# A change to a kernel

A Trainium2 kernel in Tile for eight cores. Each change is traced through the code before it is run; then its result is given, and at the end why.

## The inputs

From the reference program:

~~~python
kernel_name = 'mk_adj_preln_d2_adj_r2_31dd20'
~~~

The reference program's inputs, by name, type and shape, before any split over the cores:

~~~text
x: bfloat16 [5120, 64]
adj: bfloat16 [5120, 5120]
L0_gnn_W_u: bfloat16 [64, 64]
L0_gnn_diag_u: bfloat16 [2048]
L0_gnn_par_u: bfloat16 [2]
L0_gnn_W_i: bfloat16 [64, 64]
L0_gnn_diag_i: bfloat16 [3072]
L0_gnn_par_i: bfloat16 [2]
L0_gnn_ln_gamma: bfloat16 [64]
L0_gnn_ln_beta: bfloat16 [64]
L1_gnn_weight: bfloat16 [4, 64, 64]
L1_gnn_bias: bfloat16 [64]
~~~

## The kernel

This version passes the check below.

~~~python
from concourse import bass, mybir
from concourse.masks import make_identity
F32 = mybir.dt.float32
BF16 = mybir.dt.bfloat16
AF = mybir.ActivationFunctionType
ALU = mybir.AluOpType
ET = mybir.EngineType
EPS = 1e-5
GROUPS = [list(range(8))]
ROWS8 = ("core_a", "core_b", "hbm")
def input_shard_spec():
    return {"adj": (ROWS8, None), "x": (ROWS8, None)}
def kernel(tc, ins, outs):
    nc = tc.nc
    adj, x, out = ins["adj"], ins["x"], outs[0]
    with (
        tc.sbuf_pool(name="sb", bufs=1) as sb,
        tc.sbuf_pool(name="wk", bufs=3) as wk,
        tc.psum_pool(name="ps", bufs=1) as ps,
    ):
        def bank(k, shape, dt=F32):
            return ps.tile(shape, dt, name=f"bank{k}", tag=f"b{k}")
        trecv = [sb.tile([128, 8, 64], BF16, name=f"trecv{q}") for q in range(5)]
        tfull = [sb.tile([128, 8, 64], BF16, name=f"tfull{q}") for q in range(5)]
        zf = [[sb.tile([128, 8, 64], BF16, name=f"zf{s}_{i}") for i in range(5)] for s in range(3)]
        of = [sb.tile([32, 8, 4, 64], BF16, name=f"of{r}") for r in range(5)]
        shared = [t[:] for t in trecv + tfull + zf[0] + zf[1] + zf[2] + of]
        idb = sb.tile([128, 128], BF16, name="idb")
        x_sb = sb.tile([128, 5, 64], BF16, name="x_sb")
        wui = sb.tile([128, 64], BF16, name="wui")
        dcat = sb.tile([40, 128], BF16, name="dcat")
        par = sb.tile([128, 2, 2], BF16, name="par")
        gam = sb.tile([128, 64], BF16, name="gam")
        bet = sb.tile([128, 64], BF16, name="bet")
        bia = sb.tile([128, 64], BF16, name="bia")
        wl = sb.tile([64, 4, 64], BF16, name="wl")
        w1 = ins["L1_gnn_weight"]
        nat = [[sb.tile([128, 1024], BF16, name=f"nat{q}_{i}")[:] for i in range(5)] for q in range(5)]
        loads = []
        def load(q, i):
            dma = nc.sync.dma_start(out=nat[q][i], in_=adj[i * 128:(i + 1) * 128, q * 1024:(q + 1) * 1024])
            if len(loads) >= 4:
                info = mybir.DependencyInfo(mybir.DependencyClass.Sync, mybir.DependencyReason.DATA)
                tc.add_manual_dep(dma.ins, loads[-4].ins.name, info, reason="short queue of loads")
            loads.append(dma)
        with tc.manual_schedule(engines={ET.SP, ET.Activation, ET.DVE, ET.Pool}):
            warm = sb.tile([128, 512], BF16, name="warm")
            nc.vector.memset(warm[:], 0.0)
            eps = sb.tile([128, 1], F32, name="eps")
            nc.vector.memset(eps[:], EPS)
            kind = sb.tile([128, 40], BF16, name="kind")
            nc.vector.memset(kind[:], 0.0)
            nc.vector.memset(kind[0:64, 0:16], 1.0)
            nc.vector.memset(kind[64:128, 16:40], 1.0)
            cv = nc.vector.partition_id()
            early = sb.tile([128, 1], BF16, name="early")
            nc.vector.tensor_copy(out=early[:], in_=warm[:, bass.ds(cv, 1)])
            nc.gpsimd.dma_start(out=dcat[0:16, :], in_=ins["L0_gnn_diag_u"][:].rearrange("(m p) -> m p", p=128))
            nc.gpsimd.dma_start(out=dcat[16:40, :], in_=ins["L0_gnn_diag_i"][:].rearrange("(m p) -> m p", p=128))
            make_identity(nc, idb[:])
            root = sb.tile([128, 1], F32, name="root")
            nc.scalar.activation(root[:], eps[:], AF.Sqrt)
            nc.sync.dma_start(out=x_sb[:], in_=x[:, :].rearrange("(i p) f -> p i f", p=128))
            load(0, 0)
            load(0, 1)
            nc.sync.dma_start(out=wui[0:64, :], in_=ins["L0_gnn_W_u"][:, :])
            nc.sync.dma_start(out=wui[64:128, :], in_=ins["L0_gnn_W_i"][:, :])
            load(0, 2)
            nc.sync.dma_start(out=par[:, 0, :], in_=ins["L0_gnn_par_u"][:].partition_broadcast(128))
            load(0, 3)
            nc.sync.dma_start(out=par[:, 1, :], in_=ins["L0_gnn_par_i"][:].partition_broadcast(128))
            load(0, 4)
            for q in range(1, 5):
                for i in range(5):
                    load(q, i)
            nc.sync.dma_start(out=bet[:], in_=ins["L0_gnn_ln_beta"][:].partition_broadcast(128))
            nc.sync.dma_start(out=gam[:], in_=ins["L0_gnn_ln_gamma"][:].partition_broadcast(128))
            nc.sync.dma_start(out=wl[:], in_=w1.rearrange("k i o -> i k o"))
            nc.sync.dma_start(out=bia[:], in_=ins["L1_gnn_bias"][:].partition_broadcast(128))
        with (
            tc.collective(replica_groups=GROUPS, shared_outs=shared, sems=20) as cc,
            tc.manual_schedule(engines={ET.PE, ET.DVE, ET.Activation}),
        ):
            sems = iter(cc.sems)
            def sender(dsts):
                s, left, total = next(sems), list(dsts), [0]
                def send(dst, src, **pat):
                    total[0] += cc.remote_dma_broadcast_einops(dst, src, remote_sem=s, **pat)
                    left.pop()
                    if not left:
                        cc.wait_inc(s, total[0], acquire=list(dsts))
                return send
            def senders(tiles, *sizes):
                out, k = [], 0
                for n in sizes:
                    out += [sender([t[:] for t in tiles[k:k + n]])] * n
                    k += n
                return out
            send_t = senders(trecv, 3, 1, 1)
            send_f = senders(tfull, 3, 1, 1)
            send_z = [senders(zf[0], 1, 1, 1, 1, 1), senders(zf[1], 3, 1, 1), senders(zf[2], 3, 1, 1)]
            send_o = senders(of, 2, 2, 1)
            AG = dict(repeat="R p f -> S p R f")
            wp = bank(7, [128, 512])
            for _ in range(7):
                nc.tensor.matmul(wp[:], lhsT=warm[:, 0:128], rhs=warm[:], start=True, stop=True)
            at = {}
            ntr = [0]
            def transposes(k, eng):
                q, r = k // 5, k % 5
                pt = bank(2 + ntr[0] % 3, [128, 8, 128], BF16)
                for d in range(8):
                    nc.tensor.transpose(pt[:, d, :], nat[q][r][:, d * 128:(d + 1) * 128], idb[:])
                t = sb.tile([128, 8, 128], BF16, name=f"at{q}_{r}")
                if eng == "a":
                    nc.scalar.copy(
                        out=t[:].rearrange("p d n -> p (d n)").bitcast(F32),
                        in_=pt[:].rearrange("p d n -> p (d n)").bitcast(F32),
                    )
                else:
                    nc.vector.tensor_copy(out=t[:], in_=pt[:])
                ntr[0] += 1
                at[q, r] = t
            mv = sb.tile([128, 5, 2], F32, name="mv0")
            st = sb.tile([128, 5, 6], F32, name="st0")
            xr = [sb.tile([128, 2, 64], BF16, name=f"xr{i}") for i in range(5)]
            rs = sb.tile([128, 5], F32, name="rs0")
            cf = sb.tile([128, 2], F32, name="cf")
            dc = sb.tile([128, 40], F32, name="dc")
            sc = sb.tile([128, 5], F32, name="sc")
            hbs = [sb.tile([128, 64], BF16, name=f"hb{i}") for i in range(5)]
            et = [sb.tile([128, 64], BF16, name=f"e{i}") for i in range(5)]
            e = [t[:] for t in et]
            TILES = (range(0, 2), range(2, 5))
            hT = [sb.tile([128, len(g), 128], BF16, name=f"hT{k}") for k, g in enumerate(TILES)]
            hTp = [bank(5 + k, [128, len(g), 128], BF16) for k, g in enumerate(TILES)]
            hwp = {}
            def e_center(k):
                for i in TILES[k]:
                    nc.vector.bn_stats(st[:, i, :], x_sb[:, i, :])
                for i in TILES[k]:
                    nc.vector.bn_aggr(mv[:, i, :], st[:, i, :])
                for i in TILES[k]:
                    nc.vector.tensor_scalar(
                        out=xr[i][:], in0=x_sb[:, i, :].unsqueeze(1).to_broadcast([128, 2, 64]), scalar1=mv[:, i, 0:1], scalar2=0.0,
                        op0=ALU.subtract, op1=ALU.max,
                    )
            def e_transpose(k):
                for j, i in enumerate(TILES[k]):
                    nc.tensor.transpose(hTp[k][:, j, :], xr[i][:].rearrange("p a f -> p (a f)"), idb[:])
            def e_mask(k):
                n = len(TILES[k])
                nc.vector.tensor_tensor(
                    out=hT[k][:], in0=hTp[k][:],
                    in1=kind[:, bass.ds(cv * 5 + TILES[k][0], n)].unsqueeze(2).to_broadcast([128, n, 128]),
                    op=ALU.mult,
                )
            def e_weight(k):
                hwp[k] = bank(7 - 2 * k, [128, len(TILES[k]), 64])
                for j in range(len(TILES[k])):
                    nc.tensor.matmul(hwp[k][:, j, :], lhsT=hT[k][:, j, :], rhs=wui[:], start=True, stop=True)
            def e_add(k):
                for j, i in enumerate(TILES[k]):
                    nc.vector.scalar_tensor_tensor(
                        out=e[i], in0=hwp[k][:, j, :], scalar=sc[:, i:i + 1], in1=hbs[i][:],
                        op0=ALU.mult, op1=ALU.add,
                    )
            e_center(0)
            e_transpose(0)
            e_center(1)
            nc.scalar.activation(rs[:], mv[:, :, 1], AF.Sqrt, bias=eps[:], scale=1.0)
            transposes(0, "a")
            e_mask(0)
            nc.vector.reciprocal(rs[:], rs[:])
            dT = bank(7, [128, 40], BF16)
            nc.tensor.transpose(dT[:], dcat[:], idb[0:40, 0:40])
            dTs = sb.tile([128, 40], F32, name="dTs")
            nc.vector.tensor_copy(out=dTs[:], in_=dT[:])
            e_transpose(1)
            e_mask(1)
            for i in range(5):
                nc.gpsimd.tensor_tensor(
                    out=hbs[i][:], in0=xr[i][:, 0, :], in1=rs[:, i:i + 1].to_broadcast([128, 64]), op=ALU.mult
                )
            nc.vector.tensor_tensor(out=cf[:], in0=par[:, :, 0], in1=par[:, :, 1], op=ALU.mult)
            for j, m in enumerate((slice(0, 16), slice(16, 40))):
                nc.vector.tensor_scalar(
                    out=dc[:, m], in0=dTs[:, m], scalar1=cf[:, j:j + 1], scalar2=None, op0=ALU.mult
                )
            nc.vector.tensor_tensor(out=sc[:], in0=dc[:, bass.ds(cv * 5, 5)], in1=rs[:], op=ALU.mult)
            transposes(1, "a")
            e_weight(0)
            transposes(2, "a")
            e_weight(1)
            e_add(0)
            e_add(1)
            transposes(3, "a")
            base = sb.tile([128, 5, 64], F32, name="base")
            gamn = sb.tile([128, 64], F32, name="gamn")
            wst = sb.tile([64, 4, 64], BF16, name="wst")
            def norm_constants():
                nc.vector.scalar_tensor_tensor(
                    out=base[:], in0=base[:], scalar=-1.0, in1=bet[:].unsqueeze(1).to_broadcast([128, 5, 64]),
                    op0=ALU.mult, op1=ALU.subtract,
                )
                nc.scalar.activation(gamn[:], gam[:], AF.Copy, scale=-1.0)
            def cheb_constants():
                nc.scalar.activation(wst[:, 0, :], wl[:, 3, :], AF.Copy, scale=-4.0)
                nc.scalar.activation(wst[:, 1, :], wl[:, 2, :], AF.Copy, scale=-2.0)
                nc.vector.scalar_tensor_tensor(
                    out=wst[:, 2, :], in0=wl[:, 3, :], scalar=3.0, in1=wl[:, 1, :], op0=ALU.mult, op1=ALU.subtract
                )
                nc.vector.tensor_tensor(out=wst[:, 3, :], in0=wl[:, 2, :], in1=wl[:, 0, :], op=ALU.subtract)
            tps = {}
            def tpart(k):
                q, r = k // 5, k % 5
                if r == 0:
                    tps[q] = bank(q % 2, [128, 8, 64])
                for d in range(8):
                    nc.tensor.matmul(
                        tps[q][:, d, :], lhsT=nat[q][r][:, d * 128:(d + 1) * 128], rhs=e[r],
                        start=(r == 0 and d == 0), stop=(r == 4), skip_group_check=True,
                    )
                if r == 4 and q != 3:
                    tsend(q)
            def tsend(q):
                tb = wk.tile([128, 8, 64], BF16, name="tb", tag="tb")
                nc.scalar.copy(out=tb[:], in_=tps[q][:])
                send_t[q](trecv[q][:], tb[:], rearrange="R p S f -> S p R f")
            def tsum(q):
                tm = wk.tile([128, 64], BF16, name="tm", tag="tm")
                with nc.allow_low_precision("sum in fp32, result used as bf16"):
                    nc.vector.tensor_reduce(
                        out=tm[:], in_=trecv[q][:].rearrange("p s f -> p f s"), op=ALU.add, axis=mybir.AxisListType.X
                    )
                send_f[q](tfull[q][:], tm[:], **AG)
            HB = [5, 6, 2, 3, 4]
            hps = {}
            def hcell(q, r):
                if r not in hps:
                    hps[r] = bank(HB[r], [128, 64])
                for d in range(8):
                    nc.tensor.matmul(
                        hps[r][:], lhsT=at[q, r][:, d, :], rhs=tfull[q][:, d, :],
                        start=(q == 0 and d == 0), stop=(q == 4 and d == 7),
                    )
            transposes(4, "a")
            for k in range(5):
                tpart(k)
            for i in range(5):
                nc.gpsimd.tensor_tensor(out=base[:, i, :], in0=x_sb[:, i, :], in1=hbs[i][:], op=ALU.add)
            for k in range(5, 20):
                tpart(k)
                transposes(k, "av"[k % 2])
            tpart(20)
            transposes(20, "a")
            tsend(3)
            tsum(0)
            tpart(21)
            transposes(21, "a")
            tsum(1)
            tpart(22)
            transposes(22, "a")
            tsum(2)
            tpart(23)
            transposes(23, "v")
            tpart(24)
            transposes(24, "a")
            tsum(3)
            for q, r in ((0, 0), (0, 1), (1, 0), (1, 1), (2, 0), (2, 1), (0, 2), (1, 2), (2, 2), (3, 0), (3, 1)):
                hcell(q, r)
            tsum(4)
            norm_constants()
            cheb_constants()
            x1n = [sb.tile([128, 64], F32, name=f"x1n_{r}") for r in range(5)]
            s1s = [sb.tile([128, 64], F32, name=f"s1_{r}") for r in range(5)]
            w0s = [sb.tile([128, 64], BF16, name=f"w0_{r}") for r in range(5)]
            wT = [sb.tile([64, 128], BF16, name=f"wT{r}") for r in range(5)]
            ps3 = [sb.tile([128, 64], BF16, name=f"p3_{r}") for r in range(5)]
            gs = [sb.tile([128, 3, 64], F32, name=f"g{r}") for r in range(5)]
            xb = [sb.tile([128, 64], F32, name=f"xb{r}") for r in range(5)]
            mean_h, rs_h, mean_x, rs_x = {}, {}, {}, {}
            class Norms:
                def __init__(self, name, n):
                    self.st = sb.tile([128, n, 6], F32, name=f"st{name}")
                    self.mv = sb.tile([128, n, 2], F32, name=f"mv{name}")
                    self.rs = sb.tile([128, n], F32, name=f"rs{name}")
                def stats(self, j, src):
                    nc.vector.bn_stats(self.st[:, j, :], src)
                def aggr(self, j):
                    nc.vector.bn_aggr(self.mv[:, j, :], self.st[:, j, :])
                    return self.mv[:, j, 0:1], self.rs[:, j:j + 1]
                def sqrt(self):
                    nc.scalar.activation(self.rs[:], self.mv[:, :, 1], AF.Sqrt, bias=eps[:], scale=1.0)
                def recip(self):
                    nc.vector.reciprocal(self.rs[:], self.rs[:])
            def scaled_h(r):
                nc.vector.scalar_tensor_tensor(
                    out=s1s[r][:], in0=hps[r][:], scalar=mean_h[r], in1=gamn[:], op0=ALU.subtract, op1=ALU.mult
                )
            def minus_x1(r):
                nc.vector.scalar_tensor_tensor(
                    out=x1n[r][:], in0=s1s[r][:], scalar=rs_h[r], in1=base[:, r, :], op0=ALU.mult, op1=ALU.add
                )
            def w_transpose(r):
                pt = bank(7, [64, 128], BF16)
                nc.tensor.transpose(pt[:], w0s[r][:], idb[:])
                nc.scalar.copy(out=wT[r][:].bitcast(F32), in_=pt[:].bitcast(F32))
            def w_weight(r):
                pw = bank(0, [128, 4, 64])
                nc.tensor.matmul(
                    pw[:].rearrange("p k o -> p (k o)"), lhsT=wT[r][:], rhs=wst[:].rearrange("p k o -> p (k o)"),
                    start=True, stop=True,
                )
                nc.scalar.activation(ps3[r][:], pw[:, 0, :], AF.Copy, scale=rs_x[r])
                send_z[0][r](zf[0][r][:], ps3[r][:], **AG)
                nc.scalar.activation(gs[r][:], pw[:, 1:4, :], AF.Copy, scale=rs_x[r])
                nc.gpsimd.tensor_tensor(out=xb[r][:], in0=gs[r][:, 2, :], in1=x1n[r][:], op=ALU.subtract)
                nc.gpsimd.tensor_tensor(out=xb[r][:], in0=xb[r][:], in1=bia[:], op=ALU.add)
            def h_norm(r):
                n = Norms(f"h{r}", 1)
                n.stats(0, hps[r][:])
                mean_h[r], rs_h[r] = n.aggr(0)
                n.sqrt()
                return n
            def step(k):
                n = Norms(f"s{k}", 2 if k < 3 else 1)
                if k < 4:
                    scaled_h(k + 1)
                n.stats(0, x1n[k][:])
                if k < 3:
                    n.stats(1, hps[k + 2][:])
                mean_x[k], rs_x[k] = n.aggr(0)
                if k < 3:
                    mean_h[k + 2], rs_h[k + 2] = n.aggr(1)
                n.sqrt()
                nc.vector.tensor_scalar(
                    out=w0s[k][:], in0=x1n[k][:], scalar1=mean_x[k], scalar2=0.0, op0=ALU.subtract, op1=ALU.min
                )
                if k < 4:
                    minus_x1(k + 1)
                n.recip()
            hcell(4, 0)
            n0 = h_norm(0)
            scaled_h(0)
            hcell(4, 1)
            n1 = h_norm(1)
            n0.recip()
            minus_x1(0)
            n1.recip()
            hcell(3, 2)
            hcell(4, 2)
            step(0)
            for q in range(5):
                hcell(q, 3)
            w_transpose(0)
            step(1)
            hcell(0, 4)
            hcell(1, 4)
            w_weight(0)
            hcell(2, 4)
            hcell(3, 4)
            w_transpose(1)
            hcell(4, 4)
            step(2)
            w_weight(1)
            def block_of(i, c):
                m = 5 * c + i
                return m // 8, m % 8
            BANKS = [[1, 5, 6, 2, 3], [4, 0, 7, 1, 5], [6, 2, 3, 4, 0]]
            acc = [[None] * 5 for _ in range(3)]
            def cell(s, r, i, first, last):
                for k in range(8):
                    q, d = block_of(i, k)
                    nc.tensor.matmul(
                        acc[s][r][:], lhsT=at[q, r][:, d, :], rhs=zf[s][i][:, k, :],
                        start=(first and k == 0), stop=(last and k == 7),
                    )
            def done(s, r):
                if s < 2:
                    v = wk.tile([128, 64], BF16, name="v", tag="v")
                    nc.vector.tensor_tensor(out=v[:], in0=acc[s][r][:], in1=gs[r][:, s, :], op=ALU.add)
                    send_z[s + 1][r](zf[s + 1][r][:], v[:], **AG)
                    return
                o = wk.tile([128, 64], BF16, name="o", tag="o")
                nc.vector.tensor_tensor(out=o[:], in0=acc[2][r][:], in1=xb[r][:], op=ALU.add)
                send_o[r](of[r][:], o[:], repeat="R (p a) f -> S p R a f", sizes={"a": 4})
                for k in {1: (0, 1), 3: (2, 3), 4: (4,)}.get(r, ()):
                    nc.sync.dma_start(
                        out=out[:, :].rearrange("(c i p a) f -> i p c (a f)", i=5, p=32, a=4)[k],
                        in_=of[k][:].rearrange("p c a f -> p c (a f)"),
                    )
            ORDERS = (
                [(r, i) for i in range(2) for r in range(5)] + [(r, 2) for r in range(4)]
                + [(r, i) for i in (3, 4) for r in range(3)] + [(3, 3), (3, 4), (4, 2), (4, 3), (4, 4)],
                [(r, i) for i in range(5) for r in range(3)] + [(r, i) for r in range(3, 5) for i in range(5)],
                [(r, i) for i in range(5) for r in range(2)] + [(r, i) for r in range(2, 5) for i in range(5)],
            )
            beside = {
                2: lambda: w_transpose(2), 3: lambda: step(3), 4: lambda: w_weight(2),
                7: lambda: w_transpose(3), 8: lambda: step(4), 9: lambda: w_weight(3),
                11: lambda: w_transpose(4), 13: lambda: w_weight(4),
            }
            for s, order in enumerate(ORDERS):
                seen = {}
                for n, (r, i) in enumerate(order):
                    if s == 0 and n in beside:
                        beside[n]()
                    if acc[s][r] is None:
                        acc[s][r] = bank(BANKS[s][r], [128, 64])
                    seen[r] = seen.get(r, 0) + 1
                    cell(s, r, i, seen[r] == 1, seen[r] == 5)
                    if seen[r] == 5:
                        done(s, r)
~~~

## The check

Each version is built for the chip and then run in the instruction-level simulator with its race detector on. The run must end, and the outputs must be finite and agree with the reference within bounds. A version can fail by a data race, a semaphore race, a deadlock, NaN or inf, wrong values, a read of memory that it has not written, or a refusal by the build. The simulator fills memory that was never written with NaN and refuses most reads of bytes that still belong to an earlier tile. Tile gives a tile its slot at its first write; tiles of one tag take their slots in the order in which the code first writes them, while other ready work may be reordered; a deadlock over slots is found when the kernel is built.

## Change 1, to the kernel above

~~~diff
--- before.py
+++ after.py
@@ -78,8 +78,8 @@
             nc.sync.dma_start(out=wl[:], in_=w1.rearrange("k i o -> i k o"))
             nc.sync.dma_start(out=bia[:], in_=ins["L1_gnn_bias"][:].partition_broadcast(128))
         with (
-            tc.collective(replica_groups=GROUPS, shared_outs=shared, sems=20) as cc,
-            tc.manual_schedule(engines={ET.PE, ET.DVE, ET.Activation}),
+            tc.collective(replica_groups=GROUPS, shared_outs=shared, sems=22) as cc,
+            tc.manual_schedule(engines={ET.PE, ET.DVE, ET.Activation, ET.Pool}),
         ):
             sems = iter(cc.sems)
             def sender(dsts):
@@ -96,8 +96,8 @@
                     out += [sender([t[:] for t in tiles[k:k + n]])] * n
                     k += n
                 return out
-            send_t = senders(trecv, 3, 1, 1)
-            send_f = senders(tfull, 3, 1, 1)
+            send_t = senders(trecv, 1, 2, 1, 1)
+            send_f = senders(tfull, 1, 2, 1, 1)
             send_z = [senders(zf[0], 1, 1, 1, 1, 1), senders(zf[1], 3, 1, 1), senders(zf[2], 3, 1, 1)]
             send_o = senders(of, 2, 2, 1)
             AG = dict(repeat="R p f -> S p R f")
@@ -221,19 +221,36 @@
                         tps[q][:, d, :], lhsT=nat[q][r][:, d * 128:(d + 1) * 128], rhs=e[r],
                         start=(r == 0 and d == 0), stop=(r == 4), skip_group_check=True,
                     )
-                if r == 4 and q != 3:
-                    tsend(q)
+                if r == 4:
+                    tb[q] = sb.tile([128, 8, 64], BF16, name=f"tb{q}")
+                    if q < 4:
+                        nc.scalar.copy(out=tb[q][:], in_=tps[q][:])
+                        return
+                    halves = [
+                        nc.scalar.copy(out=tb[q][:, 0:4, :], in_=tps[q][:, 0:4, :]),
+                        nc.vector.tensor_copy(out=tb[q][:, 4:8, :], in_=tps[q][:, 4:8, :]),
+                    ]
+                    tc.declare_no_dep(halves[1].ins, halves[0].ins, reason="two halves of one tile")
+            tb = {}
             def tsend(q):
-                tb = wk.tile([128, 8, 64], BF16, name="tb", tag="tb")
-                nc.scalar.copy(out=tb[:], in_=tps[q][:])
-                send_t[q](trecv[q][:], tb[:], rearrange="R p S f -> S p R f")
-            def tsum(q):
-                tm = wk.tile([128, 64], BF16, name="tm", tag="tm")
+                send_t[q](trecv[q][:], tb[q][:], rearrange="R p S f -> S p R f")
+            tms = [sb.tile([128, 64], BF16, name=f"tm{q}") for q in range(5)]
+            def tfsend(q):
+                send_f[q](tfull[q][:], tms[q][:], **AG)
+            def tsum(q, send=True):
                 with nc.allow_low_precision("sum in fp32, result used as bf16"):
                     nc.vector.tensor_reduce(
-                        out=tm[:], in_=trecv[q][:].rearrange("p s f -> p f s"), op=ALU.add, axis=mybir.AxisListType.X
-                    )
-                send_f[q](tfull[q][:], tm[:], **AG)
+                        out=tms[q][:], in_=trecv[q][:].rearrange("p s f -> p f s"), op=ALU.add,
+                        axis=mybir.AxisListType.X,
+                    )
+                if send:
+                    tfsend(q)
+            def tsum_pe(q):
+                pt = bank(7, [128, 64])
+                for d in range(8):
+                    nc.tensor.matmul(pt[:], lhsT=idb[:], rhs=trecv[q][:, d, :], start=d == 0, stop=d == 7)
+                nc.vector.tensor_copy(out=tms[q][:], in_=pt[:])
+                tfsend(q)
             HB = [5, 6, 2, 3, 4]
             hps = {}
             def hcell(q, r):
@@ -249,29 +266,40 @@
                 tpart(k)
             for i in range(5):
                 nc.gpsimd.tensor_tensor(out=base[:, i, :], in0=x_sb[:, i, :], in1=hbs[i][:], op=ALU.add)
+            tsend(0)
             for k in range(5, 20):
                 tpart(k)
                 transposes(k, "av"[k % 2])
+            late = sb.tile([128, 1], BF16, name="late")
+            tsum(0, send=False)
             tpart(20)
             transposes(20, "a")
-            tsend(3)
-            tsum(0)
             tpart(21)
+            nc.gpsimd.tensor_copy(out=late[:], in_=nat[4][1][:, 0:1])
+            for q in range(1, 4):
+                tsend(q)
+            tfsend(0)
             transposes(21, "a")
+            tpart(22)
+            tpart(23)
             tsum(1)
-            tpart(22)
+            tpart(24)
+            tsend(4)
             transposes(22, "a")
             tsum(2)
-            tpart(23)
-            transposes(23, "v")
-            tpart(24)
+            transposes(23, "a")
             transposes(24, "a")
             tsum(3)
-            for q, r in ((0, 0), (0, 1), (1, 0), (1, 1), (2, 0), (2, 1), (0, 2), (1, 2), (2, 2), (3, 0), (3, 1)):
-                hcell(q, r)
-            tsum(4)
+            for r in range(3):
+                hcell(0, r)
             norm_constants()
             cheb_constants()
+            for q in range(1, 3):
+                for r in range(2):
+                    hcell(q, r)
+            tsum_pe(4)
+            for q, r in ((1, 2), (2, 2), (3, 0), (3, 1)):
+                hcell(q, r)
             x1n = [sb.tile([128, 64], F32, name=f"x1n_{r}") for r in range(5)]
             s1s = [sb.tile([128, 64], F32, name=f"s1_{r}") for r in range(5)]
             w0s = [sb.tile([128, 64], BF16, name=f"w0_{r}") for r in range(5)]
@@ -314,15 +342,17 @@
                 )
                 nc.scalar.activation(ps3[r][:], pw[:, 0, :], AF.Copy, scale=rs_x[r])
                 send_z[0][r](zf[0][r][:], ps3[r][:], **AG)
-                nc.scalar.activation(gs[r][:], pw[:, 1:4, :], AF.Copy, scale=rs_x[r])
-                nc.gpsimd.tensor_tensor(out=xb[r][:], in0=gs[r][:, 2, :], in1=x1n[r][:], op=ALU.subtract)
-                nc.gpsimd.tensor_tensor(out=xb[r][:], in0=xb[r][:], in1=bia[:], op=ALU.add)
-            def h_norm(r):
-                n = Norms(f"h{r}", 1)
-                n.stats(0, hps[r][:])
-                mean_h[r], rs_h[r] = n.aggr(0)
-                n.sqrt()
-                return n
+                pws[r] = pw
+            pws = {}
+            def w_rest(r):
+                nc.scalar.activation(gs[r][:], pws[r][:, 1:4, :], AF.Copy, scale=rs_x[r])
+            def rest(r):
+                nc.vector.tensor_tensor(out=xb[r][:], in0=gs[r][:, 2, :], in1=x1n[r][:], op=ALU.subtract)
+                nc.vector.tensor_tensor(out=xb[r][:], in0=xb[r][:], in1=bia[:], op=ALU.add)
+            def second_relu(k):
+                nc.vector.tensor_scalar(
+                    out=w0s[k][:], in0=x1n[k][:], scalar1=mean_x[k], scalar2=0.0, op0=ALU.subtract, op1=ALU.min
+                )
             def step(k):
                 n = Norms(f"s{k}", 2 if k < 3 else 1)
                 if k < 4:
@@ -330,40 +360,57 @@
                 n.stats(0, x1n[k][:])
                 if k < 3:
                     n.stats(1, hps[k + 2][:])
+                if k == 1:
+                    norm[2].recip()
                 mean_x[k], rs_x[k] = n.aggr(0)
                 if k < 3:
                     mean_h[k + 2], rs_h[k + 2] = n.aggr(1)
                 n.sqrt()
-                nc.vector.tensor_scalar(
-                    out=w0s[k][:], in0=x1n[k][:], scalar1=mean_x[k], scalar2=0.0, op0=ALU.subtract, op1=ALU.min
-                )
+                second_relu(k)
                 if k < 4:
                     minus_x1(k + 1)
                 n.recip()
+            norm = [Norms(f"h{r}", 1) for r in range(3)]
+            normx = Norms("x0", 1)
             hcell(4, 0)
-            n0 = h_norm(0)
+            norm[0].stats(0, hps[0][:])
+            mean_h[0], rs_h[0] = norm[0].aggr(0)
+            norm[0].sqrt()
             scaled_h(0)
             hcell(4, 1)
-            n1 = h_norm(1)
-            n0.recip()
+            norm[1].stats(0, hps[1][:])
+            norm[0].recip()
+            mean_h[1], rs_h[1] = norm[1].aggr(0)
+            norm[1].sqrt()
             minus_x1(0)
-            n1.recip()
+            scaled_h(1)
+            normx.stats(0, x1n[0][:])
+            norm[1].recip()
+            mean_x[0], rs_x[0] = normx.aggr(0)
+            normx.sqrt()
+            second_relu(0)
+            minus_x1(1)
             hcell(3, 2)
             hcell(4, 2)
-            step(0)
+            norm[2].stats(0, hps[2][:])
+            normx.recip()
+            mean_h[2], rs_h[2] = norm[2].aggr(0)
+            norm[2].sqrt()
             for q in range(5):
                 hcell(q, 3)
+            hcell(0, 4)
             w_transpose(0)
+            hcell(1, 4)
+            hcell(2, 4)
+            w_weight(0)
+            w_rest(0)
+            hcell(3, 4)
+            hcell(4, 4)
             step(1)
-            hcell(0, 4)
-            hcell(1, 4)
-            w_weight(0)
-            hcell(2, 4)
-            hcell(3, 4)
             w_transpose(1)
-            hcell(4, 4)
+            w_weight(1)
             step(2)
-            w_weight(1)
+            w_rest(1)
             def block_of(i, c):
                 m = 5 * c + i
                 return m // 8, m % 8
@@ -397,15 +444,19 @@
                 [(r, i) for i in range(5) for r in range(2)] + [(r, i) for r in range(2, 5) for i in range(5)],
             )
             beside = {
-                2: lambda: w_transpose(2), 3: lambda: step(3), 4: lambda: w_weight(2),
-                7: lambda: w_transpose(3), 8: lambda: step(4), 9: lambda: w_weight(3),
-                11: lambda: w_transpose(4), 13: lambda: w_weight(4),
+                (0, 2): lambda: w_transpose(2),
+                (0, 4): lambda: (w_weight(2), step(3), w_rest(2)),
+                (0, 7): lambda: w_transpose(3),
+                (0, 9): lambda: (w_weight(3), step(4), w_rest(3)),
+                (0, 11): lambda: w_transpose(4),
+                (0, 13): lambda: (w_weight(4), w_rest(4)),
+                (1, 6): lambda: [rest(r) for r in range(5)],
             }
             for s, order in enumerate(ORDERS):
                 seen = {}
                 for n, (r, i) in enumerate(order):
-                    if s == 0 and n in beside:
-                        beside[n]()
+                    if (s, n) in beside:
+                        beside[s, n]()
                     if acc[s][r] is None:
                         acc[s][r] = bank(BANKS[s][r], [128, 64])
                     seen[r] = seen.get(r, 0) + 1
~~~

### Trace

1. The diff, hunk by hunk.
 - `sems=20` becomes 22; Pool joins the second `manual_schedule`.
 - `send_t` and `send_f` are grouped 1,2,1,1.
 - `tb` and `tm` become per-q `sb` tiles. `tpart` now evacuates `tps[q]`, with q=4 split between ScalarE and VectorE under `tc.declare_no_dep`.
 - `tsum_pe` (bank 7) is new.
 - The send order moves, a Pool copy into `late` is added, and transpose 23 moves to ScalarE.
 - `hcell` order moves.
 - `w_rest` and `rest` are split off; `xb` moves from Pool to VectorE.
 - `step(0)` is unrolled around `norm` and `normx`.
 - `beside` is keyed by (s, n).

2. Semaphores. Each `sender` call takes one from `cc.sems`. `send_t` takes 4, `send_f` 4, `zf[0]` 5, `zf[1]` 3, `zf[2]` 3, `of` 3. The sum is 22, which equals `sems=22`. Each group calls `cc.wait_inc` when `left` empties: q=0 alone, q=1 and 2 together, then 3, then 4. `tsum(1)` comes after both `tsend(1)` and `tsend(2)`, and `hcell(1, 0)` after `tfsend(1)` and `tfsend(2)`. Every group is complete before its first reader in the text.

3. Can the ordered Pool queue stall? Its order is the `hbs` and `base` operations, `tsend(0)`, the `late` copy, `tsend(1..3)`, `tfsend(0)`, `tfsend(1)`, `tsend(4)`, `tfsend(2)`, `tfsend(3)`, `tfsend(4)`, then the z sends and the `send_o` sends. `late` reads `nat[4][1]`, whose load depends only on earlier loads. `tsum(0, send=False)` on VectorE needs `trecv[0]`, fed by `tb[0]`, which ScalarE copied in `tpart(4)`. `tsum(1)` needs `tb[1]` and `tb[2]`, written in `tpart(9)` and `tpart(14)`. `tsend(4)` needs VectorE's half in `tpart(24)`, behind `tsum(1)`, whose inputs are sent earlier on Pool. All cores run the same order, so each wait points backwards.

4. Banks 0 and 1. Bank 0 holds `tps[0]`, `tps[2]`, `tps[4]`, then each `pw`. The copies now sit at r==4, before `tps[q+2]` starts; `tps[3]` in bank 1 is copied at `tpart(19)`. For `pw`: `w_weight(0)`, `w_rest(0)`; `w_weight(1)`, `step(2)`, `w_rest(1)`; then at n=4, 9 and 13 each `w_weight` is followed by its `w_rest`. No reader of an old `pw` follows the next one's first write. `BANKS[1][1]` is bank 0, first used after n=13 of stage 0. No slot cycle there.

5. Bank 7: `wp`, `dT`, `hwp[0]`, the `pt` of `tsum_pe`, the `w_transpose` tiles, then `acc[1][2]`. `e_add(0)` reads `hwp[0]` last, long before. In `tsum_pe`, the identity times `trecv[4][:, d, :]` accumulates over d=0..7 with `start=d == 0`, so it yields the eight-way sum in [128,64] fp32, copied to `tms[4]`. Values are right.

6. Banks 2 to 6. Transpose k uses bank 2+k%3, so 22, 23, 24 use 3, 4, 2. `hps[2]` opens bank 2 after the ScalarE copy of transpose 24. For r=2 the q order is 0,1,2,3,4; `start` falls on q=0 and `stop` on q=4 in every row. `acc[0][3]` takes bank 2 after `scaled_h(2)` in `step(1)`, and `acc[0][4]` takes bank 3 after `scaled_h(3)` in `step(2)`. `hps[4]` in bank 4 is last read by `scaled_h(4)` in `step(3)` at (0,4); bank 4 is next needed in stage 1. These close.

7. Is any norm used before its reciprocal? `norm[0].recip()` precedes `minus_x1(0)`; `norm[1].recip()` precedes `minus_x1(1)`; `normx.recip()` precedes `w_weight(0)`; `norm[2].recip()` sits in `step(1)` before `minus_x1(2)`. `mean_h[3]` and `mean_h[4]` come from `step(1)` and `step(2)`. `w0s[0]` comes from `second_relu(0)` and `w0s[1]` from `step(1)`, before each transpose.

8. `xb` is written by `rest` at (1,6), after all five `w_rest`, and first read in `done(2, r)`. `gs[r]` is written by n=13 and first read at n=17 or later in `done(0, 0)`. Both inputs and outputs are SBUF, legal on VectorE.

9. Memory growth: five `tb` of 1024 bytes and five `tms` of 128, against three slots of each before, roughly 2.3 KiB. The large arrays sum to about 145 KiB per partition (`nat` and `at` 50 KiB each, shared tiles 45), so space is ample.

10. The split evacuation. `tps[4]` is [128, 8, 64] fp32, which is 512 words, exactly one 2 KiB bank (bank 0), on all four quadrants. ScalarE reads columns 0..255 of it and VectorE columns 256..511. Question: what keeps the two apart? Both wait for the same last matmul of `tpart(24)`. Ahead on ScalarE is the copy of transpose 21; ahead on VectorE is `tsum(1)`, which waits for remote data. Neither queue waits on the other's half.

11. Their SBUF outputs `tb[4][:, 0:4, :]` and `tb[4][:, 4:8, :]` are disjoint bytes. The remaining relation is the shared bank, which Tile would serialize for a pair of engines in one tensor. `tc.declare_no_dep(halves[1].ins, halves[0].ins, ...)` names exactly that pair and removes the edge. The Trainium skill's PSUM page states that two engines in one bank and quadrant collide, ScalarE read against VectorE read included and at disjoint columns, and that readers then get wrong data. No semaphore, data edge or third instruction orders them.

12. Does chance separate them? VectorE may arrive late if `tsum(1)` is slow, but that is timing, not order. With `trecv[1]` and `trecv[2]` already in, both copies start on the same matmul completion.

13. Weighing: semaphore counts, slots, norms, `tsum_pe` and queue order all close. The one open place is the unordered pair of reads in bank 0, a bank conflict on every build of this code. The doubt is whether the detector counts two reads as a conflict; the chip rule does. The forecast is a bank conflict reported as a race.

Verdict before the run: it fails with a data race (chance of passing: 40 in 100).

### Result

The version failed with a data race.

~~~text
concourse.bass_interp.WorkerRaceCondition: Worker process crashed during simulation: 1 (exit code 1), 2 (exit code 1), 3 (exit code 1), 5 (exit code 1), 6 (exit code 1), 7 (exit code 1)
Worker 1 raised bass_rust.PsumBankConflict: PSUM bank conflict (core 0): DVE READ(bank0_720) and the earlier Activation READ(bank0_720) both use PSUM bank 6, partitions 0-31, and nothing orders them: the earlier instruction is Activation instruction #21 and engine DVE is only synchronized with Activation instructions through #17. Two engines may not access one 2048-byte PSUM bank within the same 32-partition quadrant at the same time, reads included and whether or not their bytes overlap (here partitions 0-127 on Activation and 0-127 on DVE): the bank is one single-ported RAM per partition and [cut]
Prior Instruction I-794 : ACT TensorCopy wait:S[PE_88]>=394 out=[dt.bfloat16@tb4_793_set:[[512, 128], [1, 256]]] in=[dt.float32@bank0_720_set:[[512, 128], [1, 256]]]  update:S[Activation_88]++1 layer=timed_kernel
Current Instruction I-795 : DVE TensorCopy wait:S[PE_88]>=394 out=[dt.bfloat16@tb4_793_set+256:[[512, 128], [1, 256]]] in=[dt.float32@bank0_720_set+256:[[512, 128], [1, 256]]]  update:S[DVE_88]++1 layer=timed_kernel
Prior Instruction Traceback:
File "kernel.py", line 286, in kernel
tpart(24)
File "kernel.py", line 230, in tpart
nc.scalar.copy(out=tb[q][:, 0:4, :], in_=tps[q][:, 0:4, :]),
~~~

## Trying a fix

Step 11 found it: `tc.declare_no_dep` frees I-795 (DVE, +256) from I-794, Activation #21, while DVE has synchronized only through #17. Both read `bank0_720`, the code's bank 0, which the message places in PSUM bank 6. Dropping that declaration restores the edge; the split stays. The message is cut.

~~~diff
--- before.py
+++ after.py
@@ -231,5 +231,4 @@
                         nc.vector.tensor_copy(out=tb[q][:, 4:8, :], in_=tps[q][:, 4:8, :]),
                     ]
-                    tc.declare_no_dep(halves[1].ins, halves[0].ins, reason="two halves of one tile")
             tb = {}
             def tsend(q):
~~~

Without the declaration Tile orders the two readers of `tps[4]`, so VectorE's half waits for ScalarE's. ScalarE's earlier work ends in the copy of transpose 21 and waits on nothing behind that VectorE half, so no cycle appears. No tile, semaphore or byte is added. No other `declare_no_dep` is printed. The remaining risk is a second fault that the early stop hid, in the new Pool order or the later bank reuse; the traced order makes that unlikely. Chance of passing: 88 in 100.

The patched version passed the check.

The pass confirms that the restored order removes the conflict and that no second fault stops the run; the patched version was not run on a chip. The patch cures the fault. It gives up the overlap of the two copies: the split stays, but VectorE's half now follows ScalarE's. Placing the halves in separate banks would be another place to mend.

## Why change 1 failed

The rule that decides the case is in the message and in the Trainium skill's PSUM page: two engines may not be in one bank and quadrant at once, reads included, whether or not their bytes overlap. Tile orders such a pair in one tensor unless told otherwise. Before the change a single `nc.scalar.copy` evacuated the tile, so there was no pair to order.

A chip would be harmed if the reads overlap (not run): that page measures a ScalarE read against a VectorE read raising the collision error, mostly with wrong data.

The trace in hindsight. Steps 10 and 11 decided it, and they hold. Recounts agree: 4+4+5+3+3+3 = 22 semaphores; 5760 − 3456 = 2304 bytes of growth; 50+50+45 = 145 KiB; transposes 22, 23, 24 in the banks tagged b3, b4, b2. The equal `PE_88` waits bear out step 12 in that both copies wait for the same matmul. The open doubt of step 13, whether two reads count as a conflict, is settled: the message says "reads included". The patched version's pass agrees with step 10's finding that neither queue waits on the other's half: an edge between them closes no cycle.

To carry over. When a change splits one PSUM tile's evacuation between ScalarE and VectorE and declares the two halves independent, check whether both halves lie in one 2 KiB bank and quadrant; disjoint columns and read-only access do not make that safe.
